# A change to a kernel

A Trainium2 kernel in raw Bass. Each change is traced through the code before it is run; then its result is given, and at the end why.

## The inputs

The reference program's inputs, by name, type and shape:

~~~text
x: float32 [64, 128, 256]
adj: float32 [64, 128, 128]
L0_gnn_Wq: float32 [256, 256]
L0_gnn_bq: float32 [256]
L0_gnn_Wk: float32 [256, 256]
L0_gnn_bk: float32 [256]
L0_gnn_Wv: float32 [256, 256]
L0_gnn_bv: float32 [256]
L0_gnn_Wo: float32 [256, 256]
L0_gnn_bo: float32 [256]
L0_gnn_g1: float32 [256]
L0_gnn_b1: float32 [256]
L0_gnn_g2: float32 [256]
L0_gnn_b2: float32 [256]
L0_gnn_Wf1: float32 [256, 1024]
L0_gnn_bf1: float32 [1024]
L0_gnn_Wf2: float32 [1024, 256]
L0_gnn_bf2: float32 [256]
L1_gnn_W1: float32 [256, 256]
L1_gnn_a_src1: float32 [8, 32]
L1_gnn_a_dst1: float32 [8, 32]
L1_gnn_g1: float32 [256]
L1_gnn_b1: float32 [256]
L1_gnn_W2: float32 [256, 256]
L1_gnn_a_src2: float32 [1, 256]
L1_gnn_a_dst2: float32 [1, 256]
L1_gnn_g2: float32 [256]
L1_gnn_b2: float32 [256]
~~~

## The kernel

This version passes the check below. Parts that the changes do not touch are left out, as marked.

~~~python
from contextlib import ExitStack
import concourse.bass as bass
from concourse import mybir
F32 = mybir.dt.float32
F32R = mybir.dt.float32r
ALU = mybir.AluOpType
ACT = mybir.ActivationFunctionType
AX = mybir.AxisListType.X
P = 128
D = 256
KT = D // P
G = 4
W4 = G * P
H = 8
HD = D // H
HA = HD + 1
FF = 4 * D
FT = FF // P
LOGIT_SCALE = HD ** -0.5
# ... lines 20 to 25 left out
def wait_for(eng, sem, value):
    if isinstance(value, int) and value <= 0:
        return
    eng.wait_ge(sem, value)
def build(nc, x, adj, wq, bq, wk, bk, wv, bv, wo, bo, g1, b1, g2, b2, wf1, bf1, wf2, bf2,
          w1, as1, ad1, lg1, lb1, w2, as2, ad2, lg2, lb2, out):
    NG = x.shape[0]
    NC = NG // G
    assert x.shape[1:] == (P, D) and NC >= 4 and NC % 2 == 0
    adj_kept = nc.dram_tensor("adj_kept", [NC, P, G * P], F32, kind="Internal").ap()
    ctx = ExitStack()
    with ctx:
        def sb(name, shape, dt=F32):
            return ctx.enter_context(nc.sbuf_tensor(name, shape, dt))
        def sem(name):
            return ctx.enter_context(nc.semaphore(name))
        base_of_x = (nc.sbuf_base + 31) // 32 * 32
        x_all = sb("x_all", [P, NG * D])
        adj_in = [sb(f"adj_in{r}", [P, G, P]) for r in range(2)]
        ident = sb("ident", [P, P])
        neg_half = sb("neg_half", [P, G])
        zero_g = sb("zero_g", [P, G])
        eps_l0 = sb("eps_l0", [P, G])
        eps_l1 = sb("eps_l1", [P, G])
        whl, at_wf1 = {}, 0
        at_wq = (nc.sbuf_base + 31) // 32 * 32
        for name, kt, n in (("wq", KT, D), ("wk", KT, D), ("wv", KT, D), ("wf1", KT, FF),
# ... lines 53 to 55 left out
            whl[name] = [sb(f"{name}_{part}", [P, kt, n], F32R) for part in ("hi", "lo")]
        wo_sb = sb("wo_sb", [P, KT, D])
        bo_bc, bf2_bc, c1_bc, c2_bc = (sb(n, [P, D]) for n in ("bo_bc", "bf2_bc", "c1_bc", "c2_bc"))
        warm = sb("warm", [P, G])
        cols = sb("cols", [P, 40])
        bcol = sb("bcol", [P, 14])
        cb = sb("cb", [P, 1])
        turn_coef = sb("turn_coef", [P, 3])
        turn_const = sb("turn_const", [P, 3])
        own_row = sb("own_row", [P, 1])
        far_row = sb("far_row", [P, 1])
        row_sign = sb("row_sign", [P, 1])
        row_cap = sb("row_cap", [P, 1])
        half_row = sb("half_row", [P, 2])
        exp_bias = sb("exp_bias", [P, 1])
        st = sb("st", [P, G, 6])
        mv = sb("mv", [P, G, 2])
        ve = sb("ve", [P, G])
        rstd = sb("rstd", [P, G])
        neg_mr = sb("neg_mr", [P, G])
        xn = sb("xn", [P, G, D])
        xh = sb("xh", [P, KT, W4], F32R)
        xl = sb("xl", [P, KT, W4], F32R)
# ... lines 79 to 84 stand in the diff
                t = nc.alloc_sbuf_tensor_at(name, shape, dt, offset=at[0])
                n = 4
                for d in shape[1:]:
                    n *= d
                at[0] += (n + 31) // 32 * 32
                assert at[0] <= limit, name
                return t
            return alloc
        o = overlay(base_of_x + 10 * G * D * 4, base_of_x + NG * D * 4)
        stage = {"wq": o("s_wq", [P, KT, D]), "wk": o("s_wk", [P, KT, D]), "wv": o("s_wv", [P, KT, D]),
# ... lines 95 to 116 left out
        for name in ("w1", "w2"):
            stage[name] = o(f"s_{name}", [P, KT, D])
# ... lines 119 to 141 left out
        pp = [o(f"pp{r}", [P, G, P]) for r in range(H)]
# ... lines 143 to 154 left out
        CA, CB, CC, CD = 0, NC, 2 * NC, 3 * NC
        BK = ctx.enter_context(nc.psum_tensor("BK", [P, 8, 512], F32))
        F = [BK[:, 6, :], BK[:, 7, :]]
        LE = BK[:, 0:4, :].rearrange("p r (q n) -> p r q n", n=P)
        O_ps = BK[:, 4, 0:H * HA].rearrange("p (h c) -> p h c", c=HA)
        ROWS_PS = F[1]
        T_ps = [BK[:, 4 * r + 2, 0:2 * P] for r in range(2)]
        FC_ps = [BK[:, 4 * r + 3, 384:384 + G] for r in range(2)]
        def ln_bank(i, par, kt):
            return F[kt] if isinstance(i, int) and i == 1 else BK[:, 4 * (1 - par) + kt, :]
        AT_ps = BK[:, 4, 0:D]
        WO_ps = BK[:, 5, 0:D]
# ... lines 167 to 172 stand in the diff
        setup_act = sem("setup_act")
        setup_pool = sem("setup_pool")
        s_clear = sem("s_clear")
        x_in = [sem("x_in0"), sem("x_in1")]
        adj_ld = [sem("adj_ld0"), sem("adj_ld1")]
        ln_st, ln_mv, ln_ve, ln_rs, ln_xn, ln_t, ln_xh, ln_xl = (
            sem(n) for n in ("ln_st", "ln_mv", "ln_ve", "ln_rs", "ln_xn", "ln_t", "ln_xh", "ln_xl"))
        ln_mr = sem("ln_mr")
        ln_nm = sem("ln_nm")
        ln_ld = sem("ln_ld")
        adj_t = sem("adj_t")
        adj_st = [sem("adj_st0"), sem("adj_st1")]
        sp_gates = sem("sp_gates")
        a_et, a_ft, a_qk, a_qkev, a_v, a_vev = (sem(n) for n in ("a_et", "a_ft", "a_qk", "a_qkev", "a_v", "a_vev"))
        a_l, a_nm, a_e, a_tt, a_pt, a_o, a_rs, a_ri, a_att, a_at, a_ac, a_wo, a_x = (
            sem(n) for n in ("a_l", "a_nm", "a_e", "a_tt", "a_pt", "a_o", "a_rs", "a_ri", "a_att", "a_at", "a_ac",
                             "a_wo", "a_x"))
        a_xb = sem("a_xb")
        b_xb = sem("b_xb")
        c_xb, d_xb = sem("c_xb"), sem("d_xb")
        b_h, b_gh, b_gl, b_o, b_x = (sem(n) for n in ("b_h", "b_gh", "b_gl", "b_o", "b_x"))
        c_gt, c_st_done, c_bq, c_h, c_hb, c_one = (
            sem(n) for n in ("c_gt", "c_st_done", "c_bq", "c_h", "c_hb", "c_one"))
        c_pp, c_o, c_ev, c_rec, c_att, c_x = (sem(n) for n in ("c_pp", "c_o", "c_ev", "c_rec", "c_att", "c_x"))
        r_mn, r_far, r_sh, r_e, r_c, r_t, r_q = (sem(n) for n in ("r_mn", "r_far", "r_sh", "r_e", "r_c", "r_t", "r_q"))
        r_inv = [sem("r_inv0"), sem("r_inv1")]
        d_clear = sem("d_clear")
        d_h, d_hc, d_sd, d_t, d_mx, d_tb, d_ex, d_cp = (
            sem(n) for n in ("d_h", "d_hc", "d_sd", "d_t", "d_mx", "d_tb", "d_ex", "d_cp"))
        d_q, d_ft, d_fc, d_pp, d_o, d_rec, d_y = (sem(n) for n in ("d_q", "d_ft", "d_fc", "d_pp", "d_o", "d_rec", "d_y"))
        y_out = [sem("y_out0"), sem("y_out1")]
        C_START, Y_START = 1, 16
        EPS = {CA: eps_l0, CB: eps_l0, CC: eps_l1, CD: eps_l1}
        def nm_count(c, first):
            return c if first == CA else c - (CC - NC)
# ... lines 208 to 229 left out
        setup_at = {}
        block = ctx.enter_context(nc.Block())
        first_cols = [(g1, 8), (b1, 0), (bq, 2), (bk, 4), (bv, 6)]
        later_cols = [(g2, 10), (b2, 12), (bf1, 14), (lg1, 24), (lg2, 28), (lb1, 22), (lb2, 26)]
        @block.vector
        def _(dve):
# ... lines 236 to 240 left out
            def normalise(c, i, graphs=range(G)):
                dve.wait_ge(ln_rs, c + 1)
                wait_for(dve, ln_t, c * KT)
                for g in graphs:
                    dve.tensor_scalar(xn[:, g, :], xs(i, g), mv[:, g, 0:1], rstd[:, g:g + 1],
                                      ALU.subtract, ALU.mult).then_inc(ln_xn, 1)
            def ln_lo(c):
                for kt in range(KT):
                    dve.wait_ge(ln_xh, c * KT + kt + 1)
                    dve.tensor_tensor(xl[:, kt, :], F[kt][:], xh[:, kt, :].bitcast(F32), ALU.subtract).then_inc(ln_xl, 1)
# ... lines 251 to 257 left out
            def turned_lo(c):
                for kt in range(KT):
                    dve.wait_ge(ln_xh, c * KT + kt + 1)
                    dve.tensor_tensor(by_graph(xl[:, kt, :]), turned_rows(kt), by_graph(xh[:, kt, :].bitcast(F32)),
                                      ALU.subtract).then_inc(ln_xl, 1)
            steps = [0]
            def done(ins):
                steps[0] += 1
                ins.then_inc(setup_dve, 1)
            def settle():
                dve.wait_ge(setup_dve, steps[0])
            def split(name, gain_at):
                hi, lo, w = whl[name][0], whl[name][1], stage[name]
                kts = w.shape[1]
                for kt in range(kts):
                    if gain_at is None:
                        done(dve.tensor_copy(hi[:, kt, :], w[:, kt, :]))
                    else:
                        done(dve.tensor_scalar(hi[:, kt, :], w[:, kt, :], cols[:, gain_at + kt:gain_at + kt + 1], None, ALU.mult))
                settle()
                for kt in range(kts):
                    if gain_at is None:
                        done(dve.tensor_tensor(lo[:, kt, :], w[:, kt, :], hi[:, kt, :].bitcast(F32), ALU.subtract))
# ... lines 281 to 286 stand in the diff
            for g in range(G):
                if g == 2:
                    dve.wait_ge(x_in[0], 16)
# ... lines 290 to 312 stand in the diff
                settle()
                done(dve.tensor_copy(bv_wide[:], bv_col[:].unsqueeze(2).to_broadcast([P, KT, P])))
                setup_at["wide"] = steps[0]
            def setup_biases():
                dve.wait_ge(w_late, 16 * (len(later_cols) + 2))
                dve.wait_ge(setup_pe, 3)
                done(dve.tensor_tensor(bo_bc[:], BK[:, 5, 0:D], bo_bc[:], ALU.add))
                done(dve.tensor_tensor(bcol[:, 6:14], BK[:, 4, 6:14], cols[:, 14:22], ALU.add))
                setup_at["biases"] = steps[0]
            def setup_marks():
# ... lines 323 to 325 left out
                for n, b in enumerate((cols[:, 22:24], cols[:, 26:28])):
# ... lines 327 to 330 left out
                by_offset = [ident[:, n * 64:n * 64 + 64].rearrange("p (q o) -> p o q", q=2) for n in range(2)]
                by_quadrant = ident[:].rearrange("p (q o) -> p q o", q=2)
# ... lines 333 to 335 left out
                settle()
                done(dve.tensor_tensor(half_row[:], marks[:, 0:2], marks[:, 2:4], ALU.add))
                done(dve.tensor_tensor(marks[:, 6:7], marks[:, 4:5], marks[:, 5:6], ALU.add))
                settle()
                done(dve.tensor_tensor(marks[:, 7:8], half_row[:, 0:1], half_row[:, 1:2], ALU.add))
                done(dve.tensor_scalar(row_sign[:], marks[:, 6:7], -2.0, 1.0, ALU.mult, ALU.add))
                done(dve.tensor_scalar(row_cap[:], marks[:, 6:7], FACTOR_LIMIT, 1.0, ALU.mult, ALU.add))
                settle()
                done(dve.tensor_scalar(own_row[:], marks[:, 7:8], -1.0, None, ALU.mult))
                done(dve.tensor_tensor(far_row[:], marks[:, 6:7], marks[:, 7:8], ALU.add))
                done(dve.scalar_tensor_tensor(out=row_cap[:], in0=marks[:, 7:8], scalar=RATIO_LIMIT, in1=row_cap[:], op0=ALU.mult, op1=ALU.add))
            def setup_sums(layer, side):
                name, heads = (("w1", H), ("w2", 1))[layer]
                dve.wait_ge(w_l1, 16 * 6)
                settle()
                done(dve.tensor_tensor(prod[:], stage[name][:], a_bc[2 * layer + side][:].unsqueeze(1).to_broadcast([P, KT, D]), ALU.mult))
                settle()
                done(dve.tensor_reduce(wa[:, layer, side, :, 0:heads], prod[:].rearrange("p k (h d) -> p k h d", h=heads), AX, ALU.add))
            def setup_scores(layer):
                gain_at = (24, 28)[layer]
                settle()
                for side in range(2):
                    done(dve.tensor_tensor(wag[:, layer, side], wa[:, layer, side],
                                           cols[:, gain_at:gain_at + KT].unsqueeze(2).to_broadcast([P, KT, H]), ALU.mult))
                settle()
                if layer == 0:
                    for t in range(2):
                        for at, side, first_head in ((t, 0, 0), (66 + t, 0, 2), (64 + t, 1, 0), (2 + t, 1, 2)):
                            done(dve.tensor_scalar(wst[:, :, at:at + 33:32], wag[:, 0, side, :, 4 * t + first_head:4 * t + first_head + 2],
                                                   -0.8, None, ALU.mult))
                        for at, first_head in ((64 + t, 0), (2 + t, 2)):
                            heads = slice(4 * t + first_head, 4 * t + first_head + 2)
                            done(dve.tensor_tensor(wc[:, 0, :, at:at + 33:32], wa[:, 0, 0, :, heads], wa[:, 0, 1, :, heads], ALU.add))
                    for at in (8, 72):
                        done(dve.tensor_scalar(wst[:, :, at:at + H], wag[:, 0, 1], -1.0, None, ALU.mult))
                    settle()
                    hi, lo = whl["wst1"]
                    done(dve.tensor_copy(hi[:], wst[:]))
                    settle()
                    done(dve.tensor_tensor(lo[:], wst[:], hi[:].bitcast(F32), ALU.subtract))
                else:
                    done(dve.tensor_tensor(wc[:, 1, :, 0:P:32], wa[:, 1, 0, :, 0:1].to_broadcast([P, KT, G]),
                                           wa[:, 1, 1, :, 0:1].to_broadcast([P, KT, G]), ALU.add))
                    hi, lo = whl["w2"]
# ... lines 380 to 399 left out
            def a_ft_out(i, par):
                dve.wait_ge(a_et, i + 1)
                f = ft_sb[par][:].rearrange("p g n -> p (g n)")
                dve.scalar_tensor_tensor(out=f, in0=adj_tr[par][:], scalar=1.0 / 3.0, in1=f, op0=ALU.add, op1=ALU.mult).then_inc(a_ft, 1)
# ... lines 404 to 408 left out
            def a_pt_out(sp, par, pp, r):
                dve.wait_ge(a_tt, sp * 4 + (r + 1))
                f = ft_sb[par][:, 2 * pp:2 * pp + 2, :].unsqueeze(2).to_broadcast([P, 2, KT, P])
                dve.tensor_tensor(pt_sb[pp][:, 4 * r:4 * r + 4, :].rearrange("p (g t) n -> p g t n", t=KT),
                                  LE[:, r].rearrange("p (g t) n -> p g t n", t=KT), f, ALU.mult).then_inc(a_pt, 1)
            def a_norm(s):
# ... lines 415 to 420 left out
                dve.tensor_tensor(att[:].rearrange("p (h d) -> p h d", d=HD), O_ps[:, :, 0:HD],
                                  rinv[:].unsqueeze(2).to_broadcast([P, H, HD]), ALU.mult).then_inc(a_att, 1)
# ... lines 423 to 426 left out
            def a_stats(i, half, par, graphs):
# ... lines 428 to 435 left out
                for n in graphs:
                    stats(i + CA + 1, 0 if final else i + 1, n)
            def a_step(i, half, par):
                first, tail = (isinstance(i, int) and i == n for n in (0, NC))
                for pp in range(2):
# ... lines 441 to 445 left out
                    if pp == 0 and not first:
                        ln_lo(i + CA)
# ... lines 448 to 470 left out
                    if pp == 0 and not tail:
                        a_stats(i, half, par, (2, 3))
                        dve.wait_ge(ln_st, (i + CA + 2) * G)
                    if back:
                        a_resid(*((i - 2, 2) if pp == 0 else (i - 1, 0)), s - 2)
                    if pp == 0 and not tail:
                        aggr(i + CA + 1)
# ... lines 478 to 483 stand in the diff
            a_norm(NG - 2)
            a_resid(NC - 1, 1, NG - 3)
            a_norm(NG - 1)
            a_resid(NC - 1, 2, NG - 2)
            a_resid(NC - 1, 3, NG - 1)
            def b_step(i, half, par):
                final = isinstance(i, int) and i == NC - 1
                c = CC if final else CB + 1 if i == 0 else i + CB + 2
                for f in range(FT):
# ... lines 493 to 497 left out
                    dve.tensor_tensor(gl[:, f, :], gf[f % 2][:], gh[:, f, :].bitcast(F32), ALU.subtract).then_inc(b_gl, 1)
# ... lines 499 to 529 left out
                if final:
                    ln_lo(i + CB + 1)
                for g in range(G):
# ... lines 533 to 544 left out
                    dve.tensor_tensor(xs(i, g), BK[:, 4 + g % 2, 0:D], xs(i, g), ALU.add).then_inc(b_x, 1)
# ... lines 546 to 554 left out
            def row_shifts(i):
                dve.wait_ge(r_far, i + 1)
                dve.wait_ge(r_mn, i + 1)
                dve.scalar_tensor_tensor(out=row_sh[:], in0=row_mn[:], scalar=own_row[:, 0:1], in1=far_mx[:],
                                         op0=ALU.mult, op1=ALU.add).then_inc(r_sh, 1)
# ... lines 560 to 563 left out
            def hb_out(e, par, n):
                dve.wait_ge(c_h, e * 2 + n + 1)
                wait_for(dve, c_o, (e - 1) * H)
                dve.tensor_tensor(hb_view(par)[:, 2 * n:2 * n + 2, :, 0:HD],
                                  F[n][:].rearrange("p (g h d) -> p g h d", g=2, h=H),
                                  bq_sb[par][:, 2 * n:2 * n + 2, :].unsqueeze(3).to_broadcast([P, 2, H, HD]),
                                  ALU.mult).then_inc(c_hb, 1)
# ... lines 571 to 579 left out
            def lo_part(i, par):
                for kt in range(KT):
                    dve.wait_ge(ln_xh, (i + CC) * KT + kt + 1)
                    dve.tensor_tensor(xld[par][:, kt, :], BK[:, kt, :], xhd[par][:, kt, :].bitcast(F32), ALU.subtract).then_inc(ln_xl, 1)
            def c_scale(i, h):
# ... lines 585 to 587 left out
                dve.scalar_tensor_tensor(out=pp[h][:].rearrange("p g n -> p (g n)"), in0=BK[:, h % 4, :], scalar=1.0,
                                         in1=gt_all[:, bass.ds(i * W4, W4)], op0=ALU.max, op1=ALU.mult).then_inc(c_pp, 1)
# ... lines 590 to 593 left out
            def d_bias(i, par):
# ... lines 595 to 597 left out
                dve.scalar_tensor_tensor(out=turn_bias[:], in0=turn_coef[:], scalar=d_max[:, 0:1], in1=turn_const[:],
                                         op0=ALU.mult, op1=ALU.add).then_inc(d_tb, 1)
# ... lines 600 to 602 left out
            def d_scale(i, par):
# ... lines 604 to 606 left out
                for g in range(G):
                    dve.scalar_tensor_tensor(out=pp[0][:, g, :], in0=BK[:, 4 * par + g, 0:P], scalar=f_col[:, g:g + 1], in1=gts(i, g),
                                             op0=ALU.max, op1=ALU.mult).then_inc(d_pp, 1)
            def d_norms(i, half, par, first, last):
# ... lines 611 to 613 left out
                dve.reciprocal(crec[:, first:last + 1, 0:1], BK[:, 4 * par + first:4 * par + last + 1, D:D + 1]).then_inc(d_rec, 1)
                dve.wait_ge(d_rec, i * 3 + min(first, 2) + 1)
                for g in range(first, last + 1):
                    dve.wait_ge(d_xb, i * G + g + 1)
                    dve.scalar_tensor_tensor(out=y_sb[par][:, g, :], in0=BK[:, 4 * par + g, 0:D], scalar=crec[:, g, 0:1],
                                             in1=xs(i, g), op0=ALU.mult, op1=ALU.add).then_inc(d_y, 1)
            def d_lo(i, par, kt):
                dve.wait_ge(ln_xh, (i + CD) * KT + kt + 1)
                dve.tensor_tensor(xld[par][:, kt, :], ln_bank(i, par, kt), xhd[par][:, kt, :].bitcast(F32), ALU.subtract).then_inc(ln_xl, 1)
# ... lines 623 to 666 left out
            def c2_step(i, half, par):
                at = i if isinstance(i, int) else 2
                back, old = at >= 1, at >= 2
# ... lines 670 to 688 left out
                if more and at >= 1:
# ... lines 690 to 701 left out
        def _(sp):
            def gate(sem, value):
                if isinstance(value, int) and value <= 0:
                    return
                sp.wait_ge(sem, value)
# ... lines 707 to 717 left out
            def load_a(i, half, par):
                if i == 0:
                    for n, landed in ((0, x_half), (1, x_in[0])):
                        sp.dma_start(x_all[:, 2 * n * D:(2 * n + 2) * D].rearrange("p (g d) -> p g d", d=D),
                                     x[2 * n:2 * n + 2].rearrange("g p d -> p g d")).then_inc(landed, 16)
                    for w, name, landed in ((wq, "wq", w_q), (wk, "wk", w_k), (wv, "wv", w_v)):
                        sp.dma_start(stage[name][:], kp(w)).then_inc(landed, 16)
                    load_adj(i, par)
                    sp.dma_start(stage["wo"][:], kp(wo)).then_inc(w_out, 16)
                else:
                    gate(x_in[par], half * 16)
                    sp.dma_start(x_all[:, bass.ds(i * G * D, G * D)].rearrange("p (g d) -> p g d", d=D),
                                 x[bass.ds(i * G, G)].rearrange("g p d -> p g d")).then_inc(x_in[par], 16)
                    gate(adj_t, i - 1)
                    load_adj(i, par)
                if isinstance(i, int) and i == 1:
# ... lines 734 to 739 stand in the diff
                keep_adj(i, par)
                if par == 1 and not (isinstance(i, int) and i == 1):
                    sp.wait_ge(setup_dve, setup_at["biases"])
                    sp.wait_ge(setup_act, 2)
                    sp.wait_ge(setup_pool, 3)
                    sp.wait_ge(setup_pe, 3)
# ... lines 746 to 764 left out
            for w, name in ((w1, "w1"), (w2, "w2")):
                sp.dma_start(stage[name][:], kp(w)).then_inc(w_l1, 16)
            for n, a in enumerate((as1, ad1, as2, ad2)):
                sp.dma_start(a_bc[n][:], a.rearrange("h k -> (h k)").partition_broadcast(P)).then_inc(w_l1, 16)
# ... lines 769 to 784 left out
        def _(pool):
            pool.sem_inc(c_att, C_START)
            pool.sem_inc(c_x, C_START)
            pool.memset(ident[:], 0.0).then_inc(s_ident, 1)
# ... lines 789 to 793 left out
            pool.affine_select(out=ident[:], in_=ident[:], compare_op=ALU.not_equal, fill=1.0, base=0,
                               pattern=[[-1, P]], channel_multiplier=1).then_inc(s_ident, 1)
            for r in range(2):
                pool.memset(v_sb[r][:], 1.0).then_inc(s_clear, 1)
            def add_bias(i, first, bias, signal):
                for g in range(G):
                    pool.wait_ge(ln_xn, (i + first) * G + G)
# ... lines 801 to 807 stand in the diff
            def setup_lo(name, from_stage, hi_step):
                hi, lo = whl[name]
                n_out = stage[name].shape[2]
                pool.wait_ge(setup_act, hi_step)
                pool.tensor_tensor(lo[:, :, 0:n_out], (stage if from_stage else scaled)[name][:],
                                   hi[:, :, 0:n_out].bitcast(F32), ALU.subtract).then_inc(setup_pool, 1)
# ... lines 814 to 818 left out
            def neg_mean_of(c, first):
                pool.wait_ge(ln_rs, c + 1)
                pool.tensor_tensor(ve[:], mv[:, :, 0], rstd[:], ALU.mult).then_inc(ln_mr, 1)
                pool.wait_ge(ln_mr, nm_count(c, first))
                pool.tensor_tensor(neg_mr[:], zero_g[:], ve[:], ALU.subtract).then_inc(ln_nm, 1)
                pool.wait_ge(ln_nm, nm_count(c, first))
            rstd_of(0, EPS[CA])
            for first, last in ((CA, NC - 1), (CB, NC - 1), (CC, NC - 1), (CD, NC - 1)):
                def norms(i, half, par, first=first):
# ... lines 828 to 832 left out
                    if first == CB:
                        add_bias(i, CB, bf2_bc, b_xb)
                    if first == CA and not (isinstance(i, int) and i == 0):
                        add_bias(i, CA, bo_bc, a_xb)
# ... lines 837 to 854 left out
                    if first == CA and isinstance(i, int) and i == 0:
                        pool.wait_ge(w_ff, 32)
                        setup_gain("wf1", 10)
                        pool.wait_ge(setup_dve, setup_at["biases"])
                        add_bias(0, CA, bo_bc, a_xb)
                    if first == CA and isinstance(i, int) and i == 1:
# ... lines 861 to 871 left out
                def residual_share(i, par):
                    for g in range(G):
                        pool.wait_ge(c_rec, i + 1)
                        wait_for(pool, c_x, i * G + C_START)
                        pool.tensor_tensor(atc[:, g, :].rearrange("p (h d) -> p h d", d=HD),
                                           o_sb[par][:, g, :].rearrange("p (h c) -> p h c", c=HA)[:, :, 0:HD],
                                           crec[:, g, :].unsqueeze(2).to_broadcast([P, H, HD]), ALU.mult).then_inc(c_att, 1)
# ... lines 879 to 888 left out
                if first == CC:
                    pool.wait_ge(setup_dve, setup_at["all"])
                    pool.wait_ge(ln_xn, (CC + 1) * G)
                    rstd_of(CC + 1, EPS[CC])
                    neg_mean_of(CC + 1, CC)
                (looped if first == CC else chunks)(pool, norms)
                if first == CC:
                    residual_share(NC - 2, NC % 2)
                    residual_sum(NC - 2)
                    residual_share(NC - 1, (NC - 1) % 2)
# ... lines 899 to 915 stand in the diff
                act.activation(whl[name][0][:, :, 0:stage[name].shape[2]], (stage if from_stage else scaled)[name][:],
                               ACT.Copy).then_inc(setup_act, 1)
            def ln_hi(c):
                for kt in range(KT):
                    act.wait_ge(ln_t, c * KT + kt + 1)
                    act.activation(xh[:, kt, :], F[kt][:], ACT.Copy).then_inc(ln_xh, 1)
            def turned_hi(c):
                act.wait_ge(ln_ld, (c - CB) * 256)
                for kt in range(KT):
                    act.activation(by_graph(xh[:, kt, :]), turned_rows(kt), ACT.Copy).then_inc(ln_xh, 1)
            def a_adj(i, par):
                act.wait_ge(adj_t, i + 1)
                act.activation(ft_sb[par][:].rearrange("p g n -> p (g n)"), adj_tr[par][:], ACT.Exp,
                               bias=exp_bias[:, 0:1], scale=2.0).then_inc(a_et, 1)
            def a_qk_out(i, par, n):
                dst = (q_sb, k_sb)[n // 2][par][:, n % 2, :]
                act.wait_ge(a_qk, i * 4 + n + 1)
                act.activation(dst, F[(n + 1) % 2][:], ACT.Identity, bias=bcol[:, n:n + 1],
                               scale=LOGIT_SCALE if n < 2 else 1.0).then_inc(a_qkev, 1)
            def a_v_out(i, par, n):
                act.wait_ge(a_v, i * 2 + n + 1)
                for e in range(2):
                    r = act.activation(v_sb[par][:, (2 * n + e) * H * HA:(2 * n + e + 1) * H * HA].rearrange("p (h c) -> p h c", c=HA)[:, :, 0:HD],
                                       F[1 - n][:, e * D:(e + 1) * D].rearrange("p (h c) -> p h c", c=HD), ACT.Copy)
                r.then_inc(a_vev, 1)
            def a_exps(sp, r):
                if r % 2 == 0:
                    act.wait_ge(a_nm, sp * 2 + (r // 2 + 1))
                for q in range(4):
                    j = 4 * r + q
                    e = act.activation(e_sb[:, j, :], LE[:, r, q, :], ACT.Exp, bias=nmx[:, j:j + 1], scale=1.0)
                e.then_inc(a_e, 1)
            def a_att_copy(s):
                act.wait_ge(a_at, s + 1)
                wait_for(act, a_wo, s)
                act.activation(att_t[:], AT_ps, ACT.Copy).then_inc(a_ac, 1)
            def normalise(i, first, graphs):
# ... lines 953 to 961 left out
                for g in graphs:
                    act.activation(xn[:, g, :], xs(nxt, g), ACT.Identity, scale=rstd[:, g:g + 1],
                                   bias=neg_mr[:, g:g + 1]).then_inc(ln_xn, 1)
            def a_step(i, half, par):
                first, tail = (isinstance(i, int) and i == n for n in (0, NC))
                for pp in range(2):
                    s, sp = i * G + (2 * pp - G), i * 2 + (pp - 2)
                    back = not (isinstance(s, int) and s < 2)
                    if pp == 0:
                        ln_hi(i + CA)
                    if not first:
# ... lines 973 to 978 stand in the diff
                    if not first:
                        a_exps(sp, 1)
                    if pp == 1 and not tail:
                        a_qk_out(i, par, 3)
                    if back:
                        a_att_copy(s - 2)
                    if pp == 0 and not tail:
                        a_qk_out(i, par, 0)
                    if pp == 1 and not tail:
                        normalise(i, CA, (0, 1))
# ... lines 989 to 1003 left out
                    if not tail:
                        if pp == 0:
                            a_qk_out(i, par, 2)
                            if first:
                                a_adj(i, par)
                        else:
                            normalise(i, CA, (2, 3))
# ... lines 1011 to 1016 stand in the diff
            a_att_copy(NG - 1)
            def b_step(i, half, par):
                for f in range(FT):
                    act.wait_ge(b_h, i * FT + f + 1)
                    if f == 0:
                        wait_for(act, b_o, i * G)
                    wait_for(act, b_gl, i * FT + (f - 1))
                    act.activation(gf[f % 2][:], BK[:, f % 4, :], ACT.Gelu, bias=bcol[:, 6 + f:7 + f])
                    act.activation(gh[:, f, :], BK[:, f % 4, :], ACT.Gelu, bias=bcol[:, 6 + f:7 + f]).then_inc(b_gh, 1)
# ... lines 1026 to 1032 left out
                if isinstance(i, int) and i == NC - 1:
                    act.wait_ge(setup_dve, setup_at["all"])
# ... lines 1035 to 1060 left out
            def hi_part(i, par):
                for kt in range(KT):
                    act.wait_ge(ln_t, (i + CC) * KT + kt + 1)
                    act.activation(xhd[par][:, kt, :], BK[:, kt, :], ACT.Copy).then_inc(ln_xh, 1)
            def far_minima(i):
                act.wait_ge(r_mn, i + 1)
                wait_for(act, r_sh, i)
                for to, of in ((0, 64), (64, 0)):
                    r = act.activation(far_mx[to:to + 64, :], row_mn[of:of + 64, :], ACT.Identity, bias=cb[of:of + 64, 0:1],
                                       scale=far_row[of:of + 64, 0:1])
                r.then_inc(r_far, 1)
            def row_exps(i):
                act.wait_ge(r_sh, i + 1)
                wait_for(act, r_c, i)
                for g in range(G):
                    r = act.activation(row_e[:, g * P:(g + 1) * P], ROWS_PS[:, g * P:(g + 1) * P], ACT.Exp, bias=row_sh[:, g:g + 1],
                                       scale=row_sign[:, 0:1])
                r.then_inc(r_e, 1)
            def inverse_rows(i, par, t):
                act.wait_ge(r_c, i + 1)
                wait_for(act, r_q, i * 2 - 1 + t)
                for to, of in ((0, 64), (64, 0)):
                    r = act.activation(inv[t][to:to + 64, :], row_c[par][of:of + 64, :], ACT.Copy, scale=half_row[of:of + 64, t:t + 1])
                r.then_inc(r_inv[t], 1)
            def d_hi(i, par, kt):
                act.wait_ge(ln_t, (i + CD) * KT + kt + 1)
                act.activation(xhd[par][:, kt, :], ln_bank(i, par, kt), ACT.Copy).then_inc(ln_xh, 1)
            def d_h_out(i, par, g):
                act.wait_ge(d_h, i * G + g + 1)
                act.activation(hc[par][:, g, 0:D], BK[:, 4 * par + g, 0:D], ACT.Copy).then_inc(d_hc, 1)
            def d_columns(i, par, n):
                act.wait_ge(d_h, i * G + 2 * n + 2)
                act.activation(sd[:, :, 64 * n:64 * n + 64:32],
                               BK[:, 4 * par + 2 * n:4 * par + 2 * n + 2, D:D + 2].rearrange("p g k -> p k g"), ACT.Copy).then_inc(d_sd, 1)
            def d_exps(i, par):
                for n, (dst, at, scale) in enumerate(((b_row, 0, 0.8), (e_row, P, 1.0), (f_row, P, 0.2))):
                    act.wait_ge(d_tb, i + 1)
                    wait_for(act, d_ft, i)
                    act.activation(dst[:], T_ps[par][:, at:at + P], ACT.Exp, bias=turn_bias[:, n:n + 1], scale=scale).then_inc(d_ex, 1)
            def d_f_out(i, par):
                act.wait_ge(d_ft, i + 1)
                wait_for(act, d_pp, i * G)
                act.activation(f_col[:], FC_ps[par], ACT.Copy).then_inc(d_fc, 1)
            def bq_out(i, par):
# ... lines 1105 to 1107 left out
                act.activation(bq_sb[par][:], row, ACT.Copy).then_inc(c_bq, 1)
                act.activation(hb_view(par)[:, :, :, HD], row, ACT.Copy).then_inc(c_one, 1)
            def c_out_copy(i, par, k):
# ... lines 1111 to 1114 left out
                act.activation(o_sb[par][:, :, first * HA:(first + heads) * HA],
                               BK[:, 4 + (par + k) % 2, 0:G * heads * HA].rearrange("p (g c) -> p g c", g=G), ACT.Copy).then_inc(c_ev, 1)
# ... lines 1117 to 1155 left out
        def _(pe):
            def three(dst, w_hi, w_lo, m_hi, m_lo, start, stop):
                pe.matmul(dst, w_hi, m_hi, start=start, stop=False)
                pe.matmul(dst, w_hi, m_lo, start=False, stop=False)
                return pe.matmul(dst, w_lo, m_hi, start=False, stop=stop)
            def wide(dst, name, at):
                hi, lo = whl[name]
                for kt in range(KT):
                    r = three(dst, hi[:, kt, at:at + P], lo[:, kt, at:at + P], xh[:, kt, :], xl[:, kt, :], kt == 0, kt == KT - 1)
                return r
            def tall(dst, name, g, start, par=0):
                hi, lo = whl[name]
                for kt in range(KT):
                    n = slice(g * P, (g + 1) * P)
                    pe.matmul(dst, xhd[par][:, kt, n], hi[:, kt, :], start=start and kt == 0, stop=False, skip_group_check=True)
                    pe.matmul(dst, xld[par][:, kt, n], hi[:, kt, :], start=False, stop=False, skip_group_check=True)
                    r = pe.matmul(dst, xhd[par][:, kt, n], lo[:, kt, :], start=False, stop=(kt == KT - 1), skip_group_check=True)
                return r
            def ln_turn(c, banks=F):
                pe.wait_ge(ln_xn, c * G + G)
                for kt in range(KT):
                    for g in range(G):
                        r = pe.transpose(banks[kt][:, g * P:(g + 1) * P], xn[:, g, kt * P:(kt + 1) * P], ident[:])
                    r.then_inc(ln_t, 1)
            def bias_column(dst, w, m, b_at):
                for kt in range(KT):
                    r = pe.matmul(dst, w[:, kt, m:m + P], cols[:, b_at + kt:b_at + kt + 1],
# ... lines 1183 to 1189 stand in the diff
                        r = bias_column(BK[:, 4, 2 * n + m:2 * n + m + 1], stage[name], m * P, 0)
                r.then_inc(setup_pe, 1)
            def setup_values():
                pe.wait_ge(setup_dve, setup_at["projections"])
                pe.wait_ge(w_v, 16)
                for m in range(KT):
                    r = bias_column(BK[:, 4, 4 + m:5 + m], stage["wv"], m * P, 0)
                r.then_inc(setup_pe, 1)
            def broadcast_row(dst, wide_b, name):
                for kt in range(KT):
                    r = pe.matmul(dst, wide_b[:, kt, :], stage[name][:, kt, :],
                                  start=(kt == 0), stop=(kt == KT - 1), skip_group_check=True)
                return r
            def setup_biases():
# ... lines 1204 to 1210 stand in the diff
                r.then_inc(setup_pe, 1)
            def setup_constants():
                pe.wait_ge(setup_dve, setup_at["scores"])
                pe.wait_ge(ln_xl, (NC - 1 + CB) * KT + 2)
                for layer, b_at in ((0, 22), (1, 26)):
                    bias_column(F[1][:, layer:layer + 1], wc[:, layer], 0, b_at)
# ... lines 1217 to 1223 stand in the diff
            def a_vproj(i, g):
                n, e = g // 2, g % 2
                pe.wait_ge(a_qkev, i * 4 + 3 + n)
                r = tall(F[1 - n][:, e * D:(e + 1) * D], "wv", g, e == 0)
                if e == 1:
                    r.then_inc(a_v, 1)
            def a_logits(sp, i, par, pp):
# ... lines 1231 to 1240 left out
            def a_turn(sp, r):
                pe.wait_ge(a_e, sp * 4 + (r + 1))
                for q in range(4):
                    m = pe.transpose(LE[:, r, q, :], e_sb[:, 4 * r + q, :], ident[:])
                m.then_inc(a_tt, 1)
            def a_av(s, sp, i, par, pp, g):
# ... lines 1247 to 1249 left out
                for h in range(H):
                    j, at = 4 * (h % 4) + 2 * g + h // 4, ((2 * pp + g) * H + h) * HA
                    for c in range(4):
                        rows = slice(c * HD, (c + 1) * HD)
                        m = pe.matmul(O_ps[rows, h, :], pt_sb[pp][:, j, rows], v_sb[par][:, at:at + HA],
                                      start=True, stop=True, tile_position=(0, c * HD))
                m.then_inc(a_o, 1)
            def a_attn_turn(s):
                pe.wait_ge(a_att, s + 1)
                for kt in range(KT):
                    m = pe.transpose(AT_ps[:, kt * P:(kt + 1) * P], att[:, kt * P:(kt + 1) * P], ident[:])
# ... lines 1261 to 1267 left out
            def a_step(i, half, par):
                first, tail = (isinstance(i, int) and i == n for n in (0, NC))
                for pp in range(2):
# ... lines 1271 to 1274 left out
                    if isinstance(i, int) and i == 1 and pp == 1:
                        pe.wait_ge(setup_dve, setup_at["biases"])
                    if not first:
                        a_logits(sp, i - 1, 1 - par, pp)
                    if pp == 0:
# ... lines 1280 to 1282 left out
                        ln_turn(i + CA)
# ... lines 1284 to 1289 left out
                    if not tail:
                        if pp == 0:
                            if first:
                                pe.wait_ge(setup_dve, setup_at["wq"])
# ... lines 1294 to 1319 left out
                    if not tail:
                        if pp == 0:
                            if first:
                                pe.wait_ge(setup_dve, setup_at["wk"])
                            a_proj(i, 2)
                            if first:
                                setup_values()
# ... lines 1327 to 1332 stand in the diff
            a_av(NG - 2, NG // 2 - 1, NC - 1, 1, 1, 0)
            a_out(NG - 3)
            a_attn_turn(NG - 2)
            a_av(NG - 1, NG // 2 - 1, NC - 1, 1, 1, 1)
            a_out(NG - 2)
            a_attn_turn(NG - 1)
            a_out(NG - 1)
            def b_step(i, half, par):
                pe.wait_ge(ln_xl, (i + CB) * KT + 2)
                for f in range(FT):
                    wait_for(pe, b_gh, i * FT + (f - 3))
                    wide(BK[:, f % 4, :], "wf1", f * P).then_inc(b_h, 1)
                if isinstance(i, int) and i == NC - 1:
                    pe.wait_ge(setup_dve, setup_at["all"])
                    ln_turn(i + CB + 1)
                hi, lo = whl["wf2"]
                for g in range(G):
                    dst = BK[:, 4 + g % 2, 0:D]
                    n = slice(g * P, (g + 1) * P)
                    wait_for(pe, b_x, i * G + (g - 1))
                    for f in range(FT):
                        pe.wait_ge(b_gl, i * FT + f + 1)
                        pe.matmul(dst, gh[:, f, n], hi[:, f, :], start=(f == 0), stop=False)
                        pe.matmul(dst, gl[:, f, n], hi[:, f, :], start=False, stop=False)
                        r = pe.matmul(dst, gh[:, f, n], lo[:, f, :], start=False, stop=(f == FT - 1))
# ... lines 1358 to 1366 left out
            def c1_turn(i):
                wait_for(pe, c_pp, (i - 2) * H + 6)
                ln_turn(i + CC, [BK[:, kt, :] for kt in range(KT)])
            def d_ln_turn(i, par, kt):
                pe.wait_ge(ln_xn, (i + CD) * G + G)
                pe.wait_ge(ln_xl, (i + CD) * KT)
                for g in range(G):
                    r = pe.transpose(ln_bank(i, par, kt)[:, g * P:(g + 1) * P], xn[:, g, kt * P:(kt + 1) * P], ident[:])
                r.then_inc(ln_t, 1)
            def c_st(i, kt, par):
                pe.wait_ge(ln_xl, (i + CC) * KT + 2)
                hi, lo = whl["wst1"]
                r = three(ROWS_PS[:], hi[:, kt, :], lo[:, kt, :], xhd[par][:, kt, :], xld[par][:, kt, :], kt == 0, kt == KT - 1)
                if kt == KT - 1:
                    r.then_inc(c_st_done, 1)
            def row_turn(i, par):
                pe.wait_ge(r_c, i + 1)
                for g in range(G):
                    r = pe.transpose(ROWS_PS[:, g * P:(g + 1) * P], row_c[par][:, g * P:(g + 1) * P], ident[:])
                r.then_inc(r_t, 1)
            def ratios(i, par, t):
                pe.wait_ge(r_inv[t], i + 1)
                wait_for(pe, c_pp, i * H + 4 * t)
                for g in range(G):
                    n = slice(g * P, (g + 1) * P)
                    for r in range(4):
                        rows = slice(r * 32, r * 32 + 4)
                        m = pe.matmul(BK[:, r, n], inv[t][rows, n], row_c[par][rows, n], start=True, stop=True, tile_position=(r * 32, 0))
                m.then_inc(r_q, 1)
            def c_av(i, par, h):
# ... lines 1397 to 1404 left out
                for g in range(G):
                    at = (g * heads + h - first) * HA
# ... lines 1407 to 1463 left out
            def d_h_of(i, par, g):
                hi, lo = whl["w2"]
                dst, n = BK[:, 4 * par + g, 0:D + 2], slice(g * P, (g + 1) * P)
# ... lines 1467 to 1481 left out
            def d_outer(i, par):
# ... lines 1483 to 1491 left out
                pe.matmul(FC_ps[par], f_row[:], ident[:, 0:P:32], start=True, stop=True).then_inc(d_ft, 1)
            def d_av(i, par, g):
                pe.wait_ge(d_pp, i * G + g + 1)
                pe.matmul(BK[:, 4 * par + g, 0:D + 1], pp[0][:, g, :], hc[par][:, g, :], start=True, stop=True).then_inc(d_o, 1)
# ... lines 1496 to 1539 left out
~~~

## The check

Each version is built for the chip and then run in the instruction-level simulator with its race detector on. The run must end, and the outputs must be finite and agree with the reference within bounds. A version can fail by a data race, a semaphore race, a deadlock, NaN or inf, wrong values, a read of memory that it has not written, or a refusal by the build. The simulator fills memory that was never written with NaN and refuses most reads of bytes that still belong to an earlier tile.

## Change 1, to the kernel above

~~~diff
--- before.py
+++ after.py
@@ -79,6 +79,7 @@
         REGION = 60 * 1024
         base_of_region = (nc.sbuf_base + 31) // 32 * 32
         sb("region", [P, REGION // 4 + 8])
+        col_rows = [sb(f"col_rows{n}", [P, P]) for n in range(2)]
         def overlay(base, limit):
             at = [base]
             def alloc(name, shape, dt=F32):
@@ -167,6 +168,7 @@
         w_q, w_k, w_v, w_out, w_ff, w_l1, w_cols, w_late = (
             sem(n) for n in ("w_q", "w_k", "w_v", "w_out", "w_ff", "w_l1", "w_cols", "w_late"))
         x_half = sem("x_half")
+        rows_clear, rows_turned, w_hi = sem("rows_clear"), sem("rows_turned"), sem("w_hi")
         s_ident = sem("s_ident")
         setup_dve = sem("setup_dve")
         setup_pe = sem("setup_pe")
@@ -281,6 +283,15 @@
                     else:
                         done(dve.scalar_tensor_tensor(out=lo[:, kt, :], in0=w[:, kt, :], scalar=cols[:, gain_at + kt:gain_at + kt + 1],
                                                       in1=hi[:, kt, :].bitcast(F32), op0=ALU.mult, op1=ALU.subtract))
+            def split_lo(name, gain_at, n):
+                hi, lo = whl[name]
+                for kt in range(KT):
+                    dve.wait_ge(w_hi, n * KT + kt + 1)
+                    done(dve.scalar_tensor_tensor(out=lo[:, kt, :], in0=stage[name][:, kt, :], scalar=cols[:, gain_at + kt:gain_at + kt + 1],
+                                                  in1=hi[:, kt, :].bitcast(F32), op0=ALU.mult, op1=ALU.subtract))
+                setup_at[name] = steps[0]
+            for n in range(2):
+                dve.memset(col_rows[n][:], 0.0).then_inc(rows_clear, 1)
             done(dve.memset(exp_bias[:], LOG_3_4 - 1.0))
             setup_at["constants"] = steps[0]
             dve.wait_ge(x_half, 16)
@@ -290,23 +301,24 @@
                 stats(0, 0, g)
             dve.wait_ge(ln_st, G)
             aggr(0)
-            dve.wait_ge(w_cols, 16 * len(first_cols))
-            dve.wait_ge(w_q, 16)
-            split("wq", 8)
-            setup_at["wq"] = steps[0]
+            dve.wait_ge(rows_turned, 1)
+            done(dve.tensor_copy(cols[:, 0:10], BK[:, 5, D:D + 10]))
+            setup_at["cols"] = steps[0]
             normalise(0, 0)
+            settle()
+            split_lo("wq", 8, 0)
+            ln_lo(CA)
             dve.wait_ge(setup_pe, 1)
             done(dve.tensor_tensor(bcol[:, 0:4], BK[:, 4, 0:4], cols[:, 2:6], ALU.add))
             settle()
             done(dve.tensor_scalar(bcol[:, 0:2], bcol[:, 0:2], LOGIT_SCALE, None, ALU.mult))
             setup_at["projections"] = steps[0]
-            ln_lo(CA)
-            dve.wait_ge(w_k, 16)
-            split("wk", 8)
-            setup_at["wk"] = steps[0]
-            dve.wait_ge(w_v, 16)
-            split("wv", 8)
-            setup_at["wv"] = steps[0]
+            split_lo("wk", 8, 1)
+            split_lo("wv", 8, 2)
+            def late_columns():
+                dve.wait_ge(rows_turned, 2)
+                done(dve.tensor_copy(cols[:, 10:30], BK[:, 5, D + P + 10:D + P + 30]))
+                setup_at["late"] = steps[0]
             def value_bias():
                 dve.wait_ge(setup_pe, 2)
                 done(dve.tensor_tensor(bv_col[:], BK[:, 4, 4:6], cols[:, 6:8], ALU.add))
@@ -478,6 +490,8 @@
                     if pp == 0 and first:
                         value_bias()
                         a_ft_out(i, par)
+                    if pp == 1 and first:
+                        late_columns()
             adj_turn(0, 0)
             chunks(dve, a_step)
             a_step(NC, NC // 2, 0)
@@ -734,6 +748,12 @@
                     sp.wait_ge(w_cols, 16 * len(first_cols))
                     for w, name in ((wf1, "wf1"), (wf2, "wf2")):
                         sp.dma_start(stage[name][:], kp(w)).then_inc(w_ff, 16)
+                    for dst, r in ((bo_bc, bo), (bf2_bc, bf2)):
+                        sp.dma_start(dst[:], r.partition_broadcast(P)).then_inc(w_late, 16)
+                    sp.wait_ge(rows_clear, 2)
+                    for vec, at in later_cols:
+                        n = vec.shape[0] // P
+                        sp.dma_start(col_rows[1][at:at + n, :], vec.rearrange("(k p) -> k p", p=P)).then_inc(w_late, 16)
             def a_step(i, half, par):
                 if not (isinstance(i, int) and i == NC - 1):
                     load_a(i + 1, half + par, 1 - par)
@@ -801,7 +821,7 @@
                     pool.tensor_tensor(xs(i, g), xs(i, g), bias[:], ALU.add).then_inc(signal, 1)
             def setup_gain(name, gain_at):
                 w = stage[name]
-                pool.wait_ge(w_late, 16 * (len(later_cols) + 2))
+                pool.wait_ge(setup_dve, setup_at["late"])
                 pool.tensor_tensor(scaled[name][:], w[:],
                                    cols[:, gain_at:gain_at + KT].unsqueeze(2).to_broadcast([P, KT, w.shape[2]]),
                                    ALU.mult).then_inc(setup_pool, 1)
@@ -899,17 +919,17 @@
                     residual_sum(NC - 1)
         @block.scalar
         def _(act):
-            def load_columns(vectors, signal):
-                for vec, at in vectors:
-                    n = vec.shape[0] // P
-                    with nc.allow_non_contiguous_dma("a vector as columns"):
-                        act.dma_start(cols[:, at:at + n], vec.rearrange("(k p) -> p k", p=P)).then_inc(signal, 16)
-            load_columns(first_cols, w_cols)
+            act.wait_ge(rows_clear, 1)
+            for vec, at in first_cols:
+                n = vec.shape[0] // P
+                act.dma_start(col_rows[0][at:at + n, :], vec.rearrange("(k p) -> k p", p=P)).then_inc(w_cols, 16)
             act.wait_ge(s_ident, 6)
             act.activation(warm[:], zero_g[:], ACT.Exp)
-            for dst, r in ((bo_bc, bo), (bf2_bc, bf2)):
-                act.dma_start(dst[:], r.partition_broadcast(P)).then_inc(w_late, 16)
-            load_columns(later_cols, w_late)
+            def weight_hi(name, landed):
+                act.wait_ge(setup_dve, setup_at["cols"])
+                act.wait_ge(landed, 16)
+                for kt in range(KT):
+                    act.activation(whl[name][0][:, kt, :], stage[name][:, kt, :], ACT.Copy, scale=cols[:, 8 + kt:9 + kt]).then_inc(w_hi, 1)
             def setup_hi(name, from_stage, after_pool):
                 act.wait_ge(setup_pool, after_pool)
                 act.wait_ge(w_ff, 32)
@@ -973,6 +993,8 @@
                         a_exps(sp, 0)
                     if pp == 0 and not tail:
                         if first:
+                            weight_hi("wk", w_k)
+                            weight_hi("wv", w_v)
                             act.wait_ge(setup_dve, setup_at["projections"])
                         else:
                             a_adj(i, par)
@@ -1011,6 +1033,7 @@
                             a_v_out(i, par, 1)
             act.wait_ge(setup_dve, setup_at["constants"])
             act.wait_ge(s_clear, 2)
+            weight_hi("wq", w_q)
             chunks(act, a_step)
             a_step(NC, NC // 2, 0)
             a_att_copy(NG - 2)
@@ -1183,7 +1206,7 @@
                                   start=(kt == 0), stop=(kt == KT - 1), skip_group_check=True)
                 return r
             def setup_projections():
-                pe.wait_ge(w_cols, 16 * len(first_cols))
+                pe.wait_ge(setup_dve, setup_at["cols"])
                 for n, (name, landed) in enumerate((("wq", w_q), ("wk", w_k))):
                     pe.wait_ge(landed, 16)
                     for m in range(KT):
@@ -1204,7 +1227,7 @@
                 pe.wait_ge(setup_dve, setup_at["wide"])
                 pe.wait_ge(w_out, 16)
                 pe.wait_ge(w_ff, 32)
-                pe.wait_ge(w_late, 16 * (len(later_cols) + 2))
+                pe.wait_ge(setup_dve, setup_at["late"])
                 broadcast_row(BK[:, 5, 0:D], bv_wide, "wo")
                 for m in range(FT):
                     r = bias_column(BK[:, 4, 6 + m:7 + m], stage["wf1"], m * P, 12)
@@ -1217,7 +1240,16 @@
                 for n, name in enumerate(("w1", "w2")):
                     r = broadcast_row(F[0][:, n * D:(n + 1) * D], lb_wide[n], name)
                 r.then_inc(setup_pe, 1)
+            def turn_rows(n, landed, count):
+                pe.wait_ge(landed, count)
+                pe.transpose(BK[:, 5, D + n * P:D + (n + 1) * P], col_rows[n][:], ident[:]).then_inc(rows_turned, 1)
+            def turn_idle(count):
+                for _ in range(count):
+                    pe.transpose(BK[:, 5, 0:P], ident[:], ident[:])
             pe.wait_ge(s_ident, 6)
+            turn_idle(20)
+            turn_rows(0, w_cols, 16 * len(first_cols))
+            turn_idle(12)
             def a_proj(i, n):
                 wait_for(pe, *(((ln_xl, (i + CA) * KT + 2)), (ln_xl, (i + CA) * KT + 2), (a_qkev, i * 4 + 1), (a_qkev, i * 4 + 2))[n])
                 wide(F[(n + 1) % 2][:], ("wq", "wk")[n // 2], (n % 2) * P).then_inc(a_qk, 1)
@@ -1327,6 +1359,8 @@
                                 pe.wait_ge(setup_dve, setup_at["wv"])
                         else:
                             a_vproj(i, 3)
+                            if first:
+                                turn_rows(1, w_late, 16 * (len(later_cols) + 2))
             for i in range(NC):
                 a_step(i, i // 2, i % 2)
             a_step(NC, NC // 2, 0)
~~~

### Trace

1. Hunks in order.
 - `col_rows[0..1]`: two new SBUF tensors [128,128] f32, 512 B per partition each.
 - Three new semaphores: `rows_clear`, `rows_turned`, `w_hi`.
 - DVE: `split_lo`, and a memset of both `col_rows`.
 - DVE: the three `split` calls go. A copy from `BK[:, 5, 256:266]` to `cols[:, 0:10]` comes in, `ln_lo(CA)` moves ahead of the `setup_pe` wait, and `late_columns` reads `BK[:, 5, 394:414]`.
 - DVE `a_step`: `late_columns()` in step 0, pp 1.
 - SP: bias rows and later vectors are loaded in `load_a(1)`.
 - Pool `setup_gain` waits on `setup_at["late"]`.
 - ACT: row loads of the first vectors, `weight_hi` for wq before `chunks`, and for wk and wv in step 0, pp 0.
 - PE: `setup_projections` and `setup_biases` wait on DVE. `turn_rows` and `turn_idle` write bank 5. The prologue is 20 idle transposes, `turn_rows(0)`, 12 idle transposes. `turn_rows(1)` ends step 0, pp 1.

2. Index check of the columns. `first_cols` places b1 at 0, bq 2, bk 4, bv 6, g1 8, two rows each, so rows 0 to 9. The transpose puts row r in column r, and the reader takes D+0 to D+10. `later_cols` covers g2 10, b2 12, bf1 14 to 21, lb1 22, lg1 24, lb2 26, lg2 28, so rows 10 to 29. `turn_rows(1)` writes 384:512 of bank 5 and the reader takes 394:414. The bank holds 512 floats, so both fit.

3. Are all bytes of `col_rows` written before PE reads them? DVE clears 128 rows. ACT waits `rows_clear >= 1` before its five loads, and PE waits `w_cols >= 80`, so the chain memset, DMA, transpose is closed for buffer 0. SP waits `rows_clear >= 2` before the seven loads into buffer 1, and PE waits `w_late >= 144`, which is 7 loads plus 2 bias rows. The loads write disjoint rows, and each wait asks for the full total. No NaN enters the transposes.

4. `split_lo` against `weight_hi`. ACT order is wq, then `ln_hi(0)`, then wk, wv. The `w_hi` counts are 2, 4, 6; DVE waits 1,2 then 3,4 then 5,6. ACT waits `setup_at["cols"]` and the matching weight semaphore, so `cols` and `stage` are ready. DVE reads `stage[name]` only behind `w_hi`, which carries the DMA order. `settle()` precedes the wq part, so the DVE write of `cols` is complete before its use as a pointer scalar. PE waits `setup_at["wq"]` and the others, which cover lo and transitively hi. ACT Copy with a [P,1] scale is `scale*in`, as the Trainium skill gives for ACTIVATE (ScalarE: Activation LUTs); lo takes up the rounding of hi.

5. Does the moved `ln_lo(CA)` form a cycle? DVE needs `ln_xh` 1 and 2, ACT needs `ln_t`, and PE needs `ln_xn >= 4`, given by `normalise(0, 0)` before. ACT does wq's hi before `ln_hi`, waiting only on `cols` and `w_q`. The printed PE waits before `ln_turn(0)` do not need "projections". The exact place of `setup_projections` is left out, but it waits only on "cols" and weights. This closes on the printed lines.

6. Does "late" form a cycle? DVE reaches `late_columns` in step 0, pp 1 and waits for `rows_turned` 2, issued after `a_vproj(0, 3)`. SP issues the loads in `load_a(1)`, with `x_in[1]` and `adj_t` gates of zero. Pool's `setup_gain("wf1", 10)` previously preceded a wait on "biases", so its longer wait adds little. The call place of PE `setup_biases` is left out; it would have to follow `turn_rows(1)`. Nothing printed puts it earlier.

7. Bank 5 in the prologue. PE runs:
 `pe.transpose(BK[:, 5, D + n * P:D + (n + 1) * P], ...).then_inc(rows_turned, 1)`
 and directly after, `turn_idle(12)`, each `pe.transpose(BK[:, 5, 0:P], ident[:], ident[:])`.
 DVE runs `dve.wait_ge(rows_turned, 1)` and then `tensor_copy(cols[:, 0:10], BK[:, 5, D:D + 10])`. Does anything order the DVE read against the 12 idle transposes? The increment sits on the transpose before them, and they carry no wait and no increment. PE therefore writes bank 5, columns 0 to 127, on partitions 0 to 127, while DVE may read bank 5, columns 256 to 265, on the same partitions. The bytes are disjoint, but bank and all four quadrants are the same.

8. The Trainium skill (PSUM, Partial Sum Buffer) states that a TensorE write and a VectorE read on one bank and quadrant at once raise `PSUM_COLLISION`, disjoint columns included, and asks for guards by bank and quadrant. Timing: 12 transposes of 128 columns at 1.2 GHz last at least 12 × 107 ns, about 1.3 µs. DVE, if it has finished `aggr(0)`, starts its read right after the increment, inside that span. If `x_half` or `x_in[0]` data came later, the read could miss them, but nothing guarantees that, so the pair stays unordered.

9. Does the other bank 5 traffic have the same hole? The first 20 idle transposes precede `turn_rows(0)` on PE, whose matmuls start and complete in order, so the DVE read follows them. After `turn_rows(1)`, `setup_biases` waits on "late" before writing bank 5. `setup_projections` writes bank 4 and waits on "cols". Only the 12 transposes are exposed.

10. Space grows by 1 KiB per partition plus no new PSUM. The full total cannot be formed from the printed lines, and the growth is small. All operands are legal: DVE reads fp32 PSUM, and DMA touches SBUF only.

11. Weighing. Values, counts and initialisation close. A deadlock depends on an unseen call place. The unordered pair of step 7 exists on every schedule and is met in the prologue, before any other candidate. The forecast is a race report for a PSUM bank conflict between PE's idle transposes and the DVE copy of the first columns.

Verdict before the run: it fails with a data race (chance of passing: 17 in 100).

### Result

The version failed with a data race.

~~~text
PsumBankConflict: PSUM bank conflict (core 0): DVE READ(BK) and the earlier PE WRITE(BK) both use PSUM bank 5, partitions 0-31, and nothing orders them: the earlier instruction is PE instruction #33 and engine DVE is only synchronized with PE instructions through #21.
Prior Instruction I-8544 :  PE Matmult out=[dt.float32@BK_set+2560:[[4096, 128], [1, 128]]] in=[dt.float32@ident_set:[[128, 128], [1, 128]], dt.float32@ident_set:[[128, 128], [1, 128]]] start_tensor_calc=True stop_tensor_calc=True is_transpose=True tile_size=(128, 128) tile_position=(0, 0) 
Current Instruction I-152 : DVE TensorCopy wait:S[rows_turned]>=1 out=[dt.float32@cols_set:[[40, 128], [1, 10]]] in=[dt.float32@BK_set+2816:[[4096, 128], [1, 10]]]  update:S[setup_dve]++1
~~~

## Trying a fix

Step 7 found it. DVE's TensorCopy reads BK+2816, bank 5, after `rows_turned` >= 1, which covers PE through #21: 20 idle transposes and `turn_rows(0)`. The last of `turn_idle(12)`, #33, writes BK+2560 in that bank. The idle writes need a bank nobody reads then; `F[0]` is first read after `ln_t`.

~~~diff
--- before.py
+++ after.py
@@ -1246,5 +1246,5 @@
             def turn_idle(count):
                 for _ in range(count):
-                    pe.transpose(BK[:, 5, 0:P], ident[:], ident[:])
+                    pe.transpose(F[0][:, 0:P], ident[:], ident[:])
             pe.wait_ge(s_ident, 6)
             turn_idle(20)
~~~

All 32 idle transposes now write bank 6, and `ln_turn(0)` overwrites it later in the same PE queue, before `ln_t` admits ACT and DVE. Bank 5 then keeps only the row transposes, each read behind `rows_turned`, and its later writes wait on "cols" or "late". No count or space changes. The remaining risk is the left-out call place of PE `setup_biases`, which would deadlock if it came before `turn_rows(1)`, or an unseen early reader of bank 6. A pass is likely. Chance of passing: 80 in 100.

The patched version passed the check.

The run confirms that moving the idle writes to bank 6 cures the reported pair; the patched version was not run on a chip. No wait is added and no part of the change is given up. All 32 idle transposes moved together, so whether the first 20 needed to move was not tested alone. The forecast's risk over the call place of `setup_biases` rested on left-out lines; the pass shows no deadlock there.

## Why change 1 failed

The deciding rule is in the Trainium skill (PSUM, Partial Sum Buffer): two engines must not use one bank and quadrant at once, even at disjoint columns. Before the change `cols` was filled by DMA, and the prologue had neither idle transposes nor this PSUM read. On a chip, the skill measured such overlaps on trn2: the error is raised (status 1004) and colliding reads mostly return wrong data. Here that could put wrong gains and biases into `cols`, whenever the timings overlap.

The trace in hindsight. The forecast was right, and for the cause reported. Steps 7 and 8 decided it, and both hold: step 7 placed the increment before the 12 idle transposes, and step 8 applied the rule by bank and quadrant.

Step 6 rested on the call place of `setup_biases`, which is left out, and step 5 on that of `setup_projections`. The patched version keeps both and changes only the idle bank, so in the simulator neither forms a deadlock, and the row-transposed loads, the `w_hi` counts and the moved `ln_lo(CA)` pass as well.

To carry over. When filler matmuls or transposes are added after an instruction whose semaphore releases another engine's PSUM read or write, check their bank and quadrants against that access, since disjoint columns do not separate them and the earlier increment does not cover them.
